# A change to a kernel

A Trainium2 kernel in raw Bass. Each change is traced through the code before it is run; then its result is given, and at the end why.

## The inputs

From the reference program:

~~~python
kernel_name = 'mk_decoder_preln_d2_seqx_r8_6b60b1'
~~~

The reference program's inputs, by name, type and shape:

~~~text
x: float32 [8, 256, 128]
ctx_1024: float32 [8, 256, 128]
L0_attn_Wq: float32 [128, 128]
L0_attn_Wk: float32 [128, 8]
L0_attn_Wv: float32 [128, 8]
L0_attn_Wo: float32 [128, 128]
L0_xattn_Wq: float32 [128, 128]
L0_xattn_bq: float32 [128]
L0_xattn_Wk: float32 [128, 128]
L0_xattn_bk: float32 [128]
L0_xattn_Wv: float32 [128, 128]
L0_xattn_bv: float32 [128]
L0_xattn_Wo: float32 [128, 128]
L0_xattn_bo: float32 [128]
L0_ffn_router_w: float32 [8, 128]
L0_ffn_w1: float32 [8, 512, 128]
L0_ffn_b1: float32 [8, 512]
L0_ffn_w2: float32 [8, 128, 512]
L0_ffn_b2: float32 [8, 128]
L1_attn_in_proj_w: float32 [384, 128]
L1_attn_in_proj_b: float32 [384]
L1_attn_out_proj_w: float32 [128, 256]
L1_attn_out_proj_b: float32 [128]
L1_attn_dyn_w: float32 [240, 128]
L1_attn_dyn_b: float32 [240]
L1_xattn_w_q: float32 [128, 128]
L1_xattn_w_kv: float32 [128, 256]
L1_xattn_w_proj: float32 [128, 128]
L1_xattn_w_rel: float32 [1, 16]
L1_ffn_scale: float32 [128]
L1_ffn_centroids: float32 [8, 128]
L1_ffn_up_w: float32 [8, 128, 512]
L1_ffn_down_w: float32 [8, 256, 128]
~~~

## The kernel

This version passes the check below. Parts that the changes do not touch are left out, as marked.

~~~python
from contextlib import ExitStack, contextmanager
import concourse.bass as bass
from concourse import mybir
F32 = mybir.dt.float32
BF16 = mybir.dt.bfloat16
F32R = mybir.dt.float32r
I32 = mybir.dt.int32
ALU = mybir.AluOpType
ACT = mybir.ActivationFunctionType
AX = mybir.AxisListType
P = 128
B, S, D = 8, 256, 128
H, HD = 16, 8
TILES = B * S // P
HALVES = S // P
LN_EPS = 1e-5
RMS_EPS = 1e-6
SCALE = HD ** -0.5
RSQRT_SEED = 1597463007.0
QUAD = 4
# ... lines 21 to 27 left out
VW = HD + 1
# ... lines 29 to 35 left out
    def sem(nm):
        taken.append(nc.alloc_semaphore(f"{name}_{nm}"))
        return taken[-1]
# ... lines 39 to 43 left out
def newton_rsqrt(pool, done, base, var, gain, eps, y, t):
    k = 0
    def step(ins):
        nonlocal k
        ins.then_inc(done, 1)
        k += 1
        pool.wait_ge(done, base + k)
# ... lines 51 to 58 left out
NEWTON_STEPS = 14
# ... lines 60 to 74 left out
def attention_steps(n):
    out = []
    def add(kind, v, k=0):
# ... lines 78 to 95 left out
def attention_phase(nc, name, x_all, ident, layers, ctxT, scratch, stackQ, stackK, Vp):
    n = B * len(layers)
    with ExitStack() as ctx:
        def sb(nm, shape, dt):
            return ctx.enter_context(nc.sbuf_tensor(f"{name}_{nm}", shape, dt))
        def ps(nm, shape):
            return ctx.enter_context(nc.psum_tensor(f"{name}_{nm}", shape, F32))
        sem = ctx.enter_context(phase_semaphores(nc, name))
        bn = sb("bn", [P, TILES, 6], F32)
        mv = sb("mv", [P, TILES, 2], F32)
        nt = [sb(f"nt{i}", [P, TILES], F32) for i in range(2)]
        rstd = sb("rstd", [P, TILES], F32)
        xn = sb("xn", [P, HALVES, D], F32)
        xnT = [sb(f"xnT{i}", [P, S], F32) for i in range(2)]
# ... lines 110 to 152 left out
        s_norm = sem("s_norm")
        s_xbias = sem("s_xbias")
        s_xnT_mm = sem("s_xnT_mm")
        s_xnT = sem("s_xnT")
# ... lines 157 to 202 left out
        def _(sp):
# ... lines 204 to 239 left out
            for kind, v, k in STEPS:
                if kind == "read_qk":
# ... lines 242 to 245 left out
                    for qk, groups in ((0, ((0, 1, 3), (1, 1, 2), (2, 1, 1))), (1, ((0, 3, 1), (0, 2, 1), (0, 1, 1)))):
                        slot = 0
                        for part, many, times in groups:
                            src = parts[:, part:part + many, qk, :]
                            if times > 1:
                                src = parts[:, part:part + 1, qk, :].to_broadcast([P, times, S])
# ... lines 252 to 347 left out
        def _(dve):
            if rel is not None:
# ... lines 350 to 352 left out
                def step(ins):
                    nonlocal k
                    ins.then_inc(s_rel, 1)
                    k += 1
                    dve.wait_ge(s_rel, k)
# ... lines 358 to 365 left out
            for kind, v, k in STEPS:
# ... lines 367 to 391 left out
                elif kind == "max":
# ... lines 393 to 396 left out
                    dve.tensor_reduce(mx[v % 2][:, :, k:k + 1], maxP[m % 2][:, :, :], AX.X, ALU.max).then_inc(s_max, 1)
                elif kind == "read_negm":
# ... lines 399 to 401 left out
                    dve.tensor_scalar(mparts[:, 0, :], miscA[0:H, 0:S], -1.0, None, ALU.mult).then_inc(s_mhi, 1)
                    dve.wait_ge(s_mhi, v + 1)
                    dve.scalar_tensor_tensor(out=mparts[:, 1, :], in0=miscA[0:H, 0:S], scalar=-1.0,
                                             in1=mparts[:, 0, :], op0=ALU.mult, op1=ALU.subtract).then_inc(s_mlo, 1)
                elif kind == "read_fin":
# ... lines 407 to 411 left out
                    dve.reciprocal(rec[:, :, :, :], grouped[:, :, :, HD:HD + 1]).then_inc(s_rec, 1)
# ... lines 413 to 415 left out
                    dve.tensor_tensor(on[:, :, k * 64:(k + 1) * 64].rearrange("p q (h d) -> p q h d", d=HD),
                                      grouped[:, :, :, 0:HD], rec[:, :, :, :].to_broadcast([P, HALVES, 8, HD]),
                                      ALU.mult).then_inc(s_on, 1)
                elif kind == "read_out":
# ... lines 420 to 422 left out
                    dve.tensor_tensor(xt, miscB[:, 0:S].rearrange("p (q d) -> p q d", d=D), xt, ALU.add).then_inc(s_x, 1)
        @block.tensor
        def _(pe):
# ... lines 426 to 431 left out
            for kind, v, k in STEPS:
                p = v % 2
                if kind == "xnt":
                    pe.wait_ge(s_norm, v + 1)
                    if v >= 3:
                        pe.wait_ge(s_mlo, v - 2)
                    elif v >= 1:
                        pe.wait_ge(s_xnT, v)
# ... lines 440 to 442 left out
                elif kind == "qk":
                    pe.wait_ge(s_xnT, v + 1)
# ... lines 445 to 449 left out
                    pe.matmul(miscB[:, 0:S], w["wq"][:, :], xnT[v % 2][:, :], start=True, stop=True)
# ... lines 451 to 458 left out
                elif kind == "max":
                    m = H * v + k
                    if k == 0:
                        pe.wait_ge(s_load[0], loaded(v, 0))
                        if v == 0 and rel is not None:
# ... lines 464 to 472 left out
                elif kind == "negm":
# ... lines 474 to 476 left out
                    else:
                        pe.wait_ge(s_xnT, min(v + 3, n))
                    for c in range(HALVES):
                        ins = pe.transpose(miscA[0:H, c * P:(c + 1) * P], mx[v % 2][:, c, :], ident[:, :])
# ... lines 481 to 492 left out
                elif kind == "pv":
# ... lines 494 to 499 left out
                    for c in range(HALVES):
                        for g in range(QUAD):
                            at = VW * head_of(v, QUAD * k + g)
                            ins = pe.matmul(outP[32 * g:32 * g + 32, k % 2, :], Vp[v % VBUFS][:, c, at:at + 32],
# ... lines 504 to 506 left out
                elif kind == "fin":
# ... lines 508 to 513 left out
                    else:
                        pe.wait_ge(s_xnT, min(v + 5, n))
                        pe.wait_ge(s_mlo, min(v + 2, n))
                    for c in range(HALVES):
                        for j in range(2):
                            at = (2 * c + j) * P
                            ins = pe.transpose(misc_of(k)[:, at:at + P], oT[k][:, j, c * P:(c + 1) * P], ident[:, :])
                    ins.then_inc(s_fin_mm, 1)
                elif kind == "ont":
                    pe.wait_ge(s_on, 2 * v + 2)
                    for c in range(HALVES):
                        ins = pe.transpose(miscA[:, c * P:(c + 1) * P], on[:, c, :], ident[:, :])
# ... lines 526 to 534 left out
def attention_buffers(nc):
    with ExitStack() as ctx:
        def sb(nm, shape, dt):
            return ctx.enter_context(nc.sbuf_tensor(nm, shape, dt))
# ... lines 539 to 553 left out
CHUNKS = 4
CT = TILES // CHUNKS
CN = CT * P
E = 8
class Norm:
    def __init__(self, sb, ps, sem):
        self.bn = sb("bn", [P, TILES, 6], F32)
        self.mv = sb("mv", [P, TILES, 2], F32)
        self.nt = [sb(f"nt{i}", [P, TILES - CT], F32) for i in range(2)]
        self.rstd = sb("rstd", [P, TILES], F32)
        self.xnT = sb("xnT", [P, TILES * P], F32)
        self.turnP = [ps(f"turnP{i}", [P, CN]) for i in range(2)]
# ... lines 566 to 568 left out
        self.s_norm = sem("s_norm")
        self.s_turn = sem("s_turn")
        self.s_xnT = sem("s_xnT")
def norm_stats(dve, n, x_all):
    for c in range(CHUNKS):
        for i in range(CT * c, CT * c + CT):
            dve.bn_stats(n.bn[:, i, :], x_all[:, i, :]).then_inc(n.s_bn, 1)
        dve.wait_ge(n.s_bn, CT * (c + 1))
        for i in range(CT * c, CT * c + CT):
            ins = dve.bn_aggr(n.mv[:, i, :], n.bn[:, i, :])
        ins.then_inc(n.s_stat, 1)
def norm_rstd(pool, n, base=0, src=None, ready=None, gain=1.0, eps=LN_EPS, out=None):
    out = n.rstd if out is None else out
    for g, (lo, hi) in enumerate(((0, CT), (CT, TILES))):
        if ready is None:
            pool.wait_ge(n.s_stat, hi // CT)
        else:
            ready(hi)
        var = n.mv[:, lo:hi, 1] if src is None else src[:, lo:hi]
        newton_rsqrt(pool, n.s_newton, base + NEWTON_STEPS * g, var, gain, eps, out[:, lo:hi],
                     [t[:, 0:hi - lo] for t in n.nt])
def rstd_steps(c, base=0):
    return base + NEWTON_STEPS * min(c + 1, 2)
def norm_turn(pe, n, c, src, ident):
    pe.wait_ge(n.s_norm, c + 1)
    if c >= 2:
        pe.wait_ge(n.s_xnT, c - 1)
    for i in range(CT):
        ins = pe.transpose(n.turnP[c % 2][:, i * P:(i + 1) * P], src(i), ident[:, :])
    ins.then_inc(n.s_turn, 1)
def norm_copy(act, n, c):
    act.wait_ge(n.s_turn, c + 1)
    act.activation(n.xnT[:, c * CN:(c + 1) * CN], n.turnP[c % 2][:, :], ACT.Copy).then_inc(n.s_xnT, 1)
def ffn_phase(nc, name, x_all, ident, gated, experts, router, rms_scale, gate_scratch):
    n_up = 4
    n_down = 2 if gated else 4
    w_cols = experts.shape[2]
    M_COLS = (n_up + n_down) * P
    with ExitStack() as ctx:
        def sb(nm, shape, dt=F32):
            return ctx.enter_context(nc.sbuf_tensor(f"{name}_{nm}", shape, dt))
        def ps(nm, shape):
            return ctx.enter_context(nc.psum_tensor(f"{name}_{nm}", shape, F32))
        sem = ctx.enter_context(phase_semaphores(nc, name))
        n = Norm(sb, ps, sem)
        acc = sb("acc", [P, TILES * P])
        xn = acc[:, :].rearrange("p (t d) -> p t d", d=D)
        xhi = sb("xhi", [P, TILES * P], F32R)
        xlo = sb("xlo", [P, TILES * P], F32R)
        rT = sb("rT", [P, E])
        iota = sb("iota", [P, 1, E])
        lg = sb("lg", [P, TILES, E])
        lg2 = sb("lg2", [P, TILES, E])
        t8 = sb("t8", [P, TILES, E])
        first = sb("first", [P, TILES, E])
        second = sb("second", [P, TILES, E])
        gates = sb("gates", [P, TILES, E])
        best = sb("best", [P, TILES, 1])
        at = sb("at", [P, TILES, 1])
        best2 = sb("best2", [P, TILES, 1])
        g1 = sb("g1", [P, TILES, 1])
        g2 = sb("g2", [P, TILES, 1])
        gT = sb("gT", [P, P])
        gb = [sb(f"gb{i}", [P, TILES, P]) for i in range(2)]
        wts = [sb(f"wts{i}", [P, w_cols]) for i in range(2)]
        whi = [sb(f"whi{i}", [P, M_COLS], F32R) for i in range(2)]
        wlo = [sb(f"wlo{i}", [P, M_COLS], F32R) for i in range(2)]
        bias = [sb(f"bias{i}", [P, n_up + 1]) for i in range(2)]
        h32 = [sb(f"h32{i}", [P, CN]) for i in range(2)]
        hhi = [sb(f"hhi{i}", [P, n_down, CN], F32R) for i in range(2)]
        hlo = [sb(f"hlo{i}", [P, n_down, CN], F32R) for i in range(2)]
        sg = [sb(f"sg{i}", [P, CN]) for i in range(2)] if gated else None
        y = [sb(f"y{i}", [P, CN]) for i in range(2)]
        if gated:
            xs = [sb(f"xs{i}", [P, CT, D]) for i in range(2)]
            sq = sb("sq", [P, D])
            ms = sb("ms", [P, TILES])
            rms = sb("rms", [P, TILES])
            nx = sb("nx", [P, TILES, 1])
            scale_b = sb("scale_b", [P, D])
            rT2 = sb("rT2", [P, E])
            ones = sb("ones", [P, P])
        hP = [ps(f"hP{i}", [P, CN]) for i in range(n_up)]
        yP = [ps(f"yP{i}", [P, CN]) for i in range(2)]
        routeP = yP[0]
        nyP = yP[1]
# ... lines 655 to 660 stand in the diff
        s_logit = sem("s_logit")
        s_route = sem("s_route")
        s_ed = sem("s_ed")
        s_spill = sem("s_spill")
        s_gb = [sem("s_gb0"), sem("s_gb1")]
        s_wts = [sem("s_wts0"), sem("s_wts1")]
        s_whi = sem("s_whi")
        s_split = [sem("s_split0"), sem("s_split1")]
        s_xlo = sem("s_xlo")
        s_gates = sem("s_gates")
        s_gT_mm = sem("s_gT_mm")
        s_gT = sem("s_gT")
        s_clear = sem("s_clear")
        s_up = sem("s_up")
        s_sg = sem("s_sg")
        s_h = sem("s_h")
        s_hi = sem("s_hi")
        s_lo = sem("s_lo")
        s_down = sem("s_down")
        s_y = sem("s_y")
        s_acc = sem("s_acc")
        s_back = sem("s_back")
        s_x = sem("s_x")
        U = 2 * CHUNKS
        PAIRS = E // 2
        def past(i, u, k=0, per_unit=1):
            return i * (U * per_unit) + (u + 2) * per_unit + k + 1
        block = ctx.enter_context(nc.Block())
        @block.sync
        def _(sp):
            sp.dma_start(rT[:, :], router).then_inc(s_in, 16)
            if gated:
                sp.dma_start(scale_b[:, :], rms_scale.partition_broadcast(P)).then_inc(s_in, 16)
            for e in range(2):
                sp.dma_start(wts[e][:, :], experts[e]).then_inc(s_wts[e], 16)
            sp.wait_ge(s_gT, 1)
            sp.dma_start(gate_scratch, gT[:, :]).then_inc(s_spill, 16)
            sp.wait_ge(s_spill, 16)
            by_expert = gate_scratch.rearrange("(t e) p -> e t p", e=E)
            for e in range(2):
                sp.dma_start(gb[e][:, :, :], by_expert[e].partition_broadcast(P)).then_inc(s_gb[e], 16)
            with sp.Fori(0, PAIRS - 1) as i:
                for e in range(2):
                    sp.wait_ge(s_split[e], i + 1)
                    sp.dma_start(wts[e][:, :], experts[bass.ds(i * 2 + 2 + e, 1), :, :].rearrange("o p n -> p (o n)"))\
                        .then_inc(s_wts[e], 16)
                for e in range(2):
                    sp.wait_ge(s_y, past(i, CHUNKS * e + CHUNKS - 1))
                    sp.dma_start(gb[e][:, :, :], by_expert[bass.ds(i * 2 + 2 + e, 1), :, :]
                                 .rearrange("o t p -> (o t) p").partition_broadcast(P)).then_inc(s_gb[e], 16)
        @block.gpsimd
        def _(pool):
            pool.sem_inc(s_acc, 2)
            pool.iota(iota[:, 0, :], [[1, E]], base=0, channel_multiplier=0,
                      allow_small_or_imprecise_dtypes=True).then_inc(s_setup, 1)
            if gated:
                pool.memset(ones[:, :], 1.0).then_inc(s_setup, 1)
            norm_rstd(pool, n)
            def split(e, part, k, last):
                cols = slice(0, n_up * P) if part == 0 else slice(n_up * P, M_COLS)
                pool.tensor_copy(whi[e][:, cols], wts[e][:, cols]).then_inc(s_whi, 1)
                pool.wait_ge(s_whi, k)
                ins = pool.tensor_tensor(wlo[e][:, cols], wts[e][:, cols], whi[e][:, cols].bitcast(F32), ALU.subtract)
                if last:
                    if not gated:
# ... lines 726 to 733 stand in the diff
                    split(e, part, 2 * e + part + 1, part == 1)
                for c in range(2 * e, 2 * e + 2):
                    cols = slice(c * CN, (c + 1) * CN)
                    pool.wait_ge(n.s_xnT, c + 1)
                    pool.tensor_tensor(xlo[:, cols], n.xnT[:, cols], xhi[:, cols].bitcast(F32), ALU.subtract)\
                        .then_inc(s_xlo, 1)
            if gated:
                for c in range(CHUNKS):
                    xt = x_all[:, CT * c:CT * c + CT, :]
                    pool.wait_ge(s_xh, c + 1)
# ... lines 744 to 750 stand in the diff
            def add_up(i, u):
                cols = slice((u % CHUNKS) * CN, (u % CHUNKS + 1) * CN)
                pool.wait_ge(s_y, past(i, u))
                pool.wait_ge(s_acc, past(i, u - 2))
                pool.tensor_tensor(acc[:, cols], acc[:, cols], y[u % 2][:, :], ALU.add).then_inc(s_acc, 1)
            add_up(0, 0)
            add_up(0, 1)
            with pool.Fori(0, PAIRS - 1) as i:
                for u in range(2, U + 2):
                    add_up(i, u)
# ... lines 761 to 766 stand in the diff
                        split(e, part, i * 4 + 5 + 2 * e + part, part == 1)
            for u in range(2, U):
                add_up(PAIRS - 1, u)
        @block.scalar
        def _(act):
            act.sem_inc(s_hi, 2 * n_down)
            if gated:
                act.sem_inc(s_sg, 2 * n_down)
            def turned(c):
                cols = slice(c * CN, (c + 1) * CN)
                act.wait_ge(n.s_turn, c + 1)
                act.activation(n.xnT[:, cols], n.turnP[c % 2][:, :], ACT.Copy)
# ... lines 779 to 793 stand in the diff
                act.activation(rT2[:, :], rT[:, :], ACT.Square).then_inc(s_rT2, 1)
            else:
                for c in range(CHUNKS):
# ... lines 797 to 804 stand in the diff
                        for k in range(n_down):
                            act.wait_ge(s_up, i * (U * n_up) + u * n_up + 2 * k + 1)
                            act.wait_ge(s_h, past(i, u - 1, k, n_down))
                            act.activation(sg[k][:, :], hP[2 * k][:, :], ACT.Silu).then_inc(s_sg, 1)
                    for k in range(n_down):
                        if gated:
                            act.wait_ge(s_h, past(i, u, k, n_down))
                        else:
                            e = u // CHUNKS
                            act.wait_ge(s_up, i * (U * n_up) + u * n_up + k + 1)
                            act.wait_ge(s_lo, past(i, u, k - 2, n_down))
                            act.activation(h32[k % 2][:, :], hP[k][:, :], ACT.Gelu, bias=bias[e][:, k:k + 1])
                        if k == 0:
                            act.wait_ge(s_down, past(i, u - 2))
                        if gated:
                            act.activation(hhi[u % 2][:, k, :], h32[k % 2][:, :], ACT.Copy).then_inc(s_hi, 1)
                        else:
                            act.activation(hhi[u % 2][:, k, :], hP[k][:, :], ACT.Gelu, bias=bias[e][:, k:k + 1])\
                                .then_inc(s_hi, 1)
        @block.vector
        def _(dve):
            dve.sem_inc(s_lo, 2 * n_down)
            dve.sem_inc(s_y, 2)
            if gated:
                dve.sem_inc(s_h, 2 * n_down)
            norm_stats(dve, n, x_all)
            for c in range(CHUNKS):
                dve.wait_ge(n.s_newton, rstd_steps(c))
                dve.wait_ge(n.s_stat, c + 1)
                for i in range(CT * c, CT * c + CT):
                    ins = dve.tensor_scalar(xn[:, i, :], x_all[:, i, :], n.mv[:, i, 0:1], n.rstd[:, i:i + 1],
                                            ALU.subtract, ALU.mult)
                ins.then_inc(s_xh if gated else n.s_norm, 1)
            if gated:
                dve.wait_ge(s_in, 32)
                for c in range(CHUNKS):
                    dve.wait_ge(n.s_newton, rstd_steps(c, 2 * NEWTON_STEPS))
# ... lines 842 to 896 stand in the diff
                        dve.wait_ge(s_sg, past(i, u, k, n_down))
                        dve.wait_ge(s_up, i * (U * n_up) + u * n_up + 2 * k + 2)
                        dve.wait_ge(s_lo, past(i, u - 1, k, n_down))
                        dve.tensor_tensor(h32[k][:, :], hP[2 * k + 1][:, :], sg[k][:, :], ALU.mult).then_inc(s_h, 1)
                for k in range(n_down):
                    dve.wait_ge(s_hi, past(i, u, k, n_down))
                    dve.tensor_tensor(hlo[u % 2][:, k, :], h32[k % 2][:, :], hhi[u % 2][:, k, :].bitcast(F32),
                                      ALU.subtract).then_inc(s_lo, 1)
            def combine(i, u):
                e, c = divmod(u % U, CHUNKS)
                if u >= 0 and c == 0:
                    dve.wait_ge(s_gb[e], i * 16 + 16)
                gate = gb[e][:, CT * c:CT * c + CT, :].rearrange("p t q -> p (t q)")
                dve.wait_ge(s_down, past(i, u))
                dve.wait_ge(s_acc, past(i, u - 2))
                if gated:
                    dve.tensor_tensor(y[u % 2][:, :], yP[u % 2][:, :], gate, ALU.mult).then_inc(s_y, 1)
                else:
# ... lines 915 to 920 stand in the diff
            with dve.Fori(1, PAIRS) as i:
                for u in range(U):
                    cut(i, u)
                    combine(i, u - 1)
            combine(PAIRS - 1, U - 1)
            for c in range(CHUNKS):
                dve.wait_ge(s_back, c + 1)
                if gated:
                    dve.wait_ge(s_skip, c + 1)
                xt = x_all[:, CT * c:CT * c + CT, :]
                dve.tensor_tensor(xt, hP[c][:, :].rearrange("p (t d) -> p t d", d=D), xt, ALU.add).then_inc(s_x, 1)
# ... lines 932 to 953 stand in the diff
                pe.matmul(dst, whi[e][:, cols], lo, start=False, stop=False)
                return pe.matmul(dst, wlo[e][:, cols], hi, start=False, stop=stop)
            def up(i, u):
                e, c = divmod(u % U, CHUNKS)
                cols = slice(c * CN, (c + 1) * CN)
                if c == 0:
                    pe.wait_ge(s_split[e], i + u // U + 1)
                for k in range(n_up):
                    if gated:
                        blk = (2 if k % 2 == 0 else 0) + k // 2
                        pe.wait_ge(s_sg if k % 2 == 0 else s_h, past(i, u - 1, k // 2, n_down))
                    else:
                        blk = k
                        pe.wait_ge(s_hi, past(i, u - 1, k, n_down))
                    product(hP[k][:, :], e, blk, xhi[:, cols], xlo[:, cols], True, True).then_inc(s_up, 1)
            def down(i, u):
                pe.wait_ge(s_y, past(i, u - 2))
                for k in range(n_down):
                    pe.wait_ge(s_lo, past(i, u, k, n_down))
# ... lines 973 to 979 stand in the diff
                    down(i, u)
            for u in range(U - 1):
                up(PAIRS - 1, u + 1)
                down(PAIRS - 1, u)
            down(PAIRS - 1, U - 1)
            pe.wait_ge(s_acc, E * CHUNKS + 2)
            for c in range(CHUNKS):
                for i in range(CT):
                    j = CT * c + i
                    ins = pe.transpose(hP[c][:, i * P:(i + 1) * P], acc[:, j * P:(j + 1) * P], ident[:, :])
                ins.then_inc(s_back, 1)
ROUTE_TWO = 15
T = B
TAPS = 15
def across_phase(nc, name, x_all, ident, w_in, b_in, w_dyn, b_dyn, w_out, b_out):
    with ExitStack() as ctx:
        def sb(nm, shape, dt=F32):
            return ctx.enter_context(nc.sbuf_tensor(f"{name}_{nm}", shape, dt))
        def ps(nm, shape):
            return ctx.enter_context(nc.psum_tensor(f"{name}_{nm}", shape, F32))
        sem = ctx.enter_context(phase_semaphores(nc, name))
        n = Norm(sb, ps, sem)
        xn = [sb(f"xn{i}", [P, CT, D]) for i in range(2)]
        win = sb("win", [P, 3 * D])
        bin_b = sb("bin_b", [P, 3 * D])
        wdyn = sb("wdyn", [P, H * TAPS])
        bdyn_b = sb("bdyn_b", [P, H * TAPS])
        wout = sb("wout", [P, 2, D])
        bout_b = sb("bout_b", [P, 1, D])
        qkv = [sb(f"qkv{i}", [P, T, 3 * D]) for i in range(2)]
        vT = [sb(f"vT{i}", [P, P]) for i in range(2)]
        taps = [sb(f"taps{i}", [P, T * H, TAPS]) for i in range(2)]
        tstat = sb("tstat", [P, T * H, 1])
        trec = [sb(f"trec{i}", [P, T, H, 1]) for i in range(2)]
        score = sb("score", [P, T, T, H])
        astat = sb("astat", [P, T, 1, H])
        arec = sb("arec", [P, T, H, 1])
        product = [sb(f"product{i}", [P, T, D]) for i in range(2)]
        cproduct = [sb(f"cproduct{i}", [P, T, D]) for i in range(2)]
        cat = sb("cat", [P, T, 2, D])
        catT = [sb(f"catT{i}", [P, 2, P]) for i in range(2)]
        inP = [ps(f"inP{i}", [P, 3 * D]) for i in range(2)]
        attP = ps("attP", [P, 4, D])
        convP = ps("convP", [P, 4, D])
        turnP = ps("turnP", [P, 2, P])
# ... lines 1025 to 1054 left out
        def outD(m):
            return n.turnP[m % 2][:, 0:H * TAPS]
# ... lines 1057 to 1066 left out
        def _(pool):
            norm_rstd(pool, n)
            pool.wait_ge(s_w, 96)
            pool.wait_ge(n.s_norm, CHUNKS)
            pool.tensor_tensor(x_all[:, :, :], x_all[:, :, :], bout_b[:, :, :].to_broadcast([P, TILES, D]), ALU.add)\
                .then_inc(s_xb, 1)
            for half in range(HALVES):
                pool.wait_ge(s_taps, half + 1)
                tap = taps[half][:, :, :].rearrange("p (t h) k -> p t h k", h=H)
                for t in range(T):
# ... lines 1077 to 1080 left out
                    pool.tensor_tensor(cproduct[m % 2][:, :, :].rearrange("p s (h d) -> p s h d", d=HD),
                                       qkv[half][:, :, 2 * D:].rearrange("p s (h d) -> p s h d", d=HD),
                                       w.to_broadcast([P, T, H, HD]), ALU.mult).then_inc(s_cprod, 1)
        @block.scalar
        def _(act):
            for c in range(CHUNKS):
                norm_copy(act, n, c)
            for half in range(HALVES):
                for t in range(T):
# ... lines 1090 to 1093 left out
                    act.activation(vT[m % 2][:, :], turnP[:, 0, :], ACT.Copy).then_inc(s_vT, 1)
# ... lines 1095 to 1097 left out
            for half in range(HALVES):
# ... lines 1099 to 1101 left out
                for t in range(T):
# ... lines 1103 to 1106 left out
                    act.activation(catT[m % 2][:, :, :], turnP[:, :, :], ACT.Copy).then_inc(s_cat, 1)
        @block.vector
        def _(dve):
            norm_stats(dve, n, x_all)
            for c in range(CHUNKS):
# ... lines 1112 to 1115 left out
                for i in range(CT):
                    j = CT * c + i
                    ins = dve.tensor_scalar(xn[c % 2][:, i, :], x_all[:, j, :], n.mv[:, j, 0:1], n.rstd[:, j:j + 1],
                                            ALU.subtract, ALU.mult)
                ins.then_inc(n.s_norm, 1)
            dve.wait_ge(s_w, 96)
            def project(half):
                for t in range(T):
                    m = half * T + t
                    dve.wait_ge(s_in_mm, m + 1)
                    dve.tensor_tensor(qkv[half][:, t, :], inP[m % 2][:, :], bin_b[:, :], ALU.add).then_inc(s_qkv, 1)
# ... lines 1127 to 1129 left out
            def dynamic(half, t):
                dve.wait_ge(s_dyn_mm, half * T + t + 1)
                flat = taps[half][:, :, :].rearrange("p (t h) k -> p t (h k)", h=H)
                dve.tensor_tensor(flat[:, t, :], outD(half * T + t), bdyn_b[:, :], ALU.add).then_inc(s_dyn, 1)
            def tap_max(half):
# ... lines 1135 to 1137 left out
                dve.tensor_reduce(tstat[:, :, :], taps[half][:, :, :], AX.X, ALU.max).then_inc(s_tmax, 1)
                dve.wait_ge(s_tmax, 2 * half + 1)
                dve.tensor_tensor(taps[half][:, :, :], taps[half][:, :, :],
                                  tstat[:, :, :].to_broadcast([P, T * H, TAPS]), ALU.subtract).then_inc(s_tmax, 1)
            def tap_sum(half):
                dve.wait_ge(s_texp, half + 1)
                flat = trec[half][:, :, :, :].rearrange("p t h o -> p (t h) o")
                dve.tensor_reduce(flat, taps[half][:, :, :], AX.X, ALU.add).then_inc(s_tsum, 1)
                dve.wait_ge(s_tsum, half + 1)
                dve.reciprocal(flat, flat).then_inc(s_taps, 1)
            def scores(half):
                if half:
                    dve.wait_ge(s_weigh, T * half)
                for t in range(T):
# ... lines 1152 to 1156 left out
                    q = qkv[half][:, t:t + 1, 0:D].to_broadcast([P, T, D])
                    dve.tensor_tensor(product[t % 2][:, :, :], q, qkv[half][:, :, D:2 * D], ALU.mult).then_inc(s_prod, 1)
                    dve.wait_ge(s_prod, m + 1)
                    dve.tensor_reduce(score[:, t, :, :],
                                      product[t % 2][:, :, :].rearrange("p s (h d) -> p s h d", d=HD),
                                      AX.X, ALU.add).then_inc(s_score, 1)
            def softmax(half):
# ... lines 1164 to 1167 left out
                dve.tensor_reduce(astat[:, :, 0, :].rearrange("p t (h o) -> p t h o", o=1), by_source, AX.X, ALU.max).then_inc(s_amax, 1)
                dve.wait_ge(s_amax, 2 * half + 1)
                dve.tensor_tensor(score[:, :, :, :], score[:, :, :, :], astat[:, :, :, :].to_broadcast([P, T, T, H]),
                                  ALU.subtract).then_inc(s_amax, 1)
# ... lines 1172 to 1174 left out
                dve.tensor_reduce(arec[:, :, :, :], by_source, AX.X, ALU.add).then_inc(s_asum, 1)
                dve.wait_ge(s_asum, half + 1)
                dve.reciprocal(arec[:, :, :, :], arec[:, :, :, :]).then_inc(s_arec, 1)
            def weigh(half):
                for t in range(T):
# ... lines 1180 to 1185 left out
                    dve.tensor_tensor(product[t % 2][:, :, :].rearrange("p s (h d) -> p s h d", d=HD),
                                      qkv[half][:, :, 2 * D:].rearrange("p s (h d) -> p s h d", d=HD),
                                      w.to_broadcast([P, T, H, HD]), ALU.mult).then_inc(s_weigh, 1)
# ... lines 1189 to 1191 left out
            def normalise(half, j):
                g = 2 * half + j
                ts = slice(HT * j, HT * (j + 1))
                for c, (done, src, r, ready, out) in enumerate((
                        (s_att, attP, arec, s_arec, s_attn), (s_conv, convP, trec[half], s_taps, s_convn))):
                    dve.wait_ge(done, half * T + HT * (j + 1))
                    dve.wait_ge(ready, half + 1)
                    if half:
                        dve.wait_ge(s_cat_mm, T * (half - 1) + HT * (j + 1))
                    dve.tensor_tensor(cat[:, ts, c, :].rearrange("p t (h d) -> p t h d", d=HD),
                                      src[:, :, :].rearrange("p t (h d) -> p t h d", d=HD),
                                      r[:, ts, :, :].to_broadcast([P, HT, H, HD]), ALU.mult).then_inc(out, 1)
            def residual(half):
                for t in range(T):
# ... lines 1206 to 1210 left out
                    dve.tensor_tensor(xt, outP[:, :], xt, ALU.add).then_inc(s_x, 1)
# ... lines 1212 to 1226 left out
        def _(pe):
# ... lines 1228 to 1230 left out
            pe.wait_ge(n.s_xnT, CHUNKS)
            def into(m):
                half, t = divmod(m, T)
                at = (HALVES * t + half) * P
                if m >= 2:
                    pe.wait_ge(s_qkv, m - 1)
                pe.matmul(inP[m % 2][:, :], n.xnT[:, at:at + P], win[:, :], start=True, stop=True).then_inc(s_in_mm, 1)
# ... lines 1238 to 1279 left out
def build_decoder(nc, a, out):
    with ExitStack() as ctx:
        def sb(name, shape, dt=F32):
            return ctx.enter_context(nc.sbuf_tensor(name, shape, dt))
        x_all = sb("x_all", [P, TILES, D])
        ident = sb("ident", [P, P])
# ... lines 1286 to 1288 left out
        s_in = ctx.enter_context(nc.semaphore("s_in"))
        s_ident = ctx.enter_context(nc.semaphore("s_ident"))
# ... lines 1291 to 1294 left out
        with ExitStack() as kv:
            ctxT = kv.enter_context(nc.sbuf_tensor("ctxT_sb", [P, B * S], F32))
            with nc.Block() as block:
# ... lines 1298 to 1306 left out
                def _(pool):
                    pool.memset(ident[:, :], 0.0).then_inc(s_ident, 1)
                    pool.wait_ge(s_ident, 1)
                    pool.affine_select(out=ident[:, :], in_=ident[:, :], compare_op=ALU.not_equal, fill=1.0,
                                       base=0, pattern=[[-1, P]], channel_multiplier=1).then_inc(s_ident, 1)
# ... lines 1312 to 1374 left out
~~~

## The check

Each version is built for the chip and then run in the instruction-level simulator with its race detector on. The run must end, and the outputs must be finite and agree with the reference within bounds. A version can fail by a data race, a semaphore race, a deadlock, NaN or inf, wrong values, a read of memory that it has not written, or a refusal by the build. The simulator fills memory that was never written with NaN and refuses most reads of bytes that still belong to an earlier tile.

## Change 1, to the kernel above

~~~diff
--- before.py
+++ after.py
@@ -655,6 +655,7 @@
         s_in = sem("s_in")
         s_setup = sem("s_setup")
         s_sq = sem("s_sq")
+        s_ms = sem("s_ms")
         s_xh = sem("s_xh")
         s_skip = sem("s_skip")
         s_rT2 = sem("s_rT2")
@@ -726,8 +727,11 @@
                         ins = pool.tensor_copy(bias[e][:, :], wts[e][:, M_COLS:w_cols])
                     ins.then_inc(s_split[e], 1)
             if gated:
-                norm_rstd(pool, n, base=2 * NEWTON_STEPS, src=ms, ready=lambda tiles: pool.wait_ge(s_sq, tiles),
-                          gain=1.0 / D, eps=RMS_EPS, out=rms)
+                pool.tensor_tensor(ms[:, :], n.mv[:, :, 1], n.rstd[:, :], ALU.mult).then_inc(s_ms, 1)
+                pool.wait_ge(s_ms, 1)
+                pool.tensor_tensor(ms[:, :], ms[:, :], n.rstd[:, :], ALU.mult).then_inc(s_ms, 1)
+                norm_rstd(pool, n, base=2 * NEWTON_STEPS, src=ms, ready=lambda tiles: pool.wait_ge(s_ms, 2),
+                          eps=RMS_EPS, out=rms)
             for e in range(2):
                 pool.wait_ge(s_wts[e], 16)
                 for part in range(2):
@@ -744,7 +748,6 @@
                     pool.tensor_tensor(xt, xt, xn[:, CT * c:CT * c + CT, :], ALU.add).then_inc(s_skip, 1)
                 pool.wait_ge(s_skip, CHUNKS)
                 pool.wait_ge(n.s_norm, CHUNKS)
-                pool.wait_ge(s_sq, TILES)
             pool.wait_ge(n.s_turn, CHUNKS)
             pool.memset(acc[:, :], 0.0).then_inc(s_clear, 1)
             pool.wait_ge(s_clear, 1)
@@ -761,6 +764,7 @@
                     e, part = divmod(u - CHUNKS, CHUNKS)
                     if u >= CHUNKS and part < 2:
                         if part == 0:
+                            pool.wait_ge(s_whi, 4)
                             pool.wait_ge(s_wts[e], i * 16 + 32)
                             pool.wait_ge(s_down, past(i, CHUNKS * e + CHUNKS - 1))
                             pool.wait_ge(s_y, past(i, CHUNKS * e + CHUNKS - 1))
@@ -779,15 +783,10 @@
                 act.activation(xhi[:, cols], n.turnP[c % 2][:, :], ACT.Copy).then_inc(n.s_xnT, 1)
             if gated:
                 for c in range(CHUNKS):
-                    act.wait_ge(s_xh, c + 1)
+                    act.wait_ge(n.s_norm, c + 1)
                     for i in range(CT * c, CT * c + CT):
                         if i:
                             act.wait_ge(s_sq, i)
-                        act.activation(sq[:, :], xn[:, i, :], ACT.Square, accum_out=ms[:, i:i + 1]).then_inc(s_sq, 1)
-                for c in range(CHUNKS):
-                    act.wait_ge(n.s_norm, c + 1)
-                    for i in range(CT * c, CT * c + CT):
-                        act.wait_ge(s_sq, TILES + i)
                         act.activation(sq[:, :], xs[c % 2][:, i % CT, :], ACT.Square, accum_out=nx[:, i, :]).then_inc(s_sq, 1)
                     turned(c)
                 act.wait_ge(s_in, 32)
@@ -797,8 +796,6 @@
                     turned(c)
                 act.wait_ge(s_route, ROUTE_TWO)
                 act.activation(g2[:, :, :], best2[:, :, :], ACT.Exp).then_inc(s_ed, 1)
-            act.wait_ge(s_gT_mm, 1)
-            act.activation(gT[:, :], hP[0][:, 0:P], ACT.Copy).then_inc(s_gT, 1)
             with act.Fori(0, PAIRS) as i:
                 for u in range(U):
                     if gated:
@@ -842,55 +839,56 @@
                     dve.wait_ge(s_xh, c + 1)
                     if c >= 2:
                         dve.wait_ge(n.s_turn, c - 1)
-                        dve.wait_ge(s_sq, TILES + CT * (c - 1))
+                        dve.wait_ge(s_sq, CT * (c - 1))
                     for i in range(CT * c, CT * c + CT):
                         ins = dve.scalar_tensor_tensor(out=xs[c % 2][:, i % CT, :], in0=xn[:, i, :], scalar=rms[:, i:i + 1],
                                                        in1=scale_b[:, :], op0=ALU.mult, op1=ALU.mult)
                     ins.then_inc(n.s_norm, 1)
-            k = 0
-            def step(ins):
-                nonlocal k
-                ins.then_inc(s_route, 1)
-                k += 1
-                dve.wait_ge(s_route, k)
-            full = [P, TILES, E]
-            io = iota[:, :, :].to_broadcast(full)
-            def first_of(values, extreme, reduce, onehot):
-                step(dve.tensor_reduce(extreme[:, :, :], values[:, :, :], AX.X, reduce))
-                step(dve.tensor_tensor(t8[:, :, :], values[:, :, :], extreme[:, :, :].to_broadcast(full), ALU.is_equal))
-                step(dve.scalar_tensor_tensor(out=t8[:, :, :], in0=t8[:, :, :], scalar=-float(E), in1=io,
-                                              op0=ALU.mult, op1=ALU.add))
-                step(dve.tensor_reduce(at[:, :, :], t8[:, :, :], AX.X, ALU.min))
-                step(dve.tensor_scalar(at[:, :, :], at[:, :, :], float(E), None, ALU.add))
-                ins = dve.tensor_tensor(onehot[:, :, :], io, at[:, :, :].to_broadcast(full), ALU.is_equal)
-                if onehot is gates:
-                    ins.then_inc(s_gates, 1)
+            def route():
+                k = 0
+                def step(ins):
+                    nonlocal k
+                    ins.then_inc(s_route, 1)
+                    k += 1
+                    dve.wait_ge(s_route, k)
+                full = [P, TILES, E]
+                io = iota[:, :, :].to_broadcast(full)
+                def first_of(values, extreme, reduce, onehot):
+                    step(dve.tensor_reduce(extreme[:, :, :], values[:, :, :], AX.X, reduce))
+                    step(dve.tensor_tensor(t8[:, :, :], values[:, :, :], extreme[:, :, :].to_broadcast(full), ALU.is_equal))
+                    step(dve.scalar_tensor_tensor(out=t8[:, :, :], in0=t8[:, :, :], scalar=-float(E), in1=io,
+                                                  op0=ALU.mult, op1=ALU.add))
+                    step(dve.tensor_reduce(at[:, :, :], t8[:, :, :], AX.X, ALU.min))
+                    step(dve.tensor_scalar(at[:, :, :], at[:, :, :], float(E), None, ALU.add))
+                    ins = dve.tensor_tensor(onehot[:, :, :], io, at[:, :, :].to_broadcast(full), ALU.is_equal)
+                    if onehot is gates:
+                        ins.then_inc(s_gates, 1)
+                    else:
+                        step(ins)
+                dve.wait_ge(s_setup, 1)
+                dve.wait_ge(s_logit, 1)
+                if gated:
+                    dve.wait_ge(s_sq, TILES)
+                    step(dve.tensor_copy(lg2[:, 0, :], nyP[:, 0:E]))
+                    step(dve.tensor_tensor(t8[:, :, :], lg2[:, 0:1, :].to_broadcast(full), nx[:, :, :].to_broadcast(full), ALU.add))
+                    step(dve.scalar_tensor_tensor(out=lg[:, :, :], in0=routeP[:, 0:P].rearrange("p (t e) -> p t e", e=E), scalar=-2.0,
+                                                  in1=t8[:, :, :], op0=ALU.mult, op1=ALU.add))
+                    first_of(lg, best, ALU.min, gates)
                 else:
-                    step(ins)
-            dve.wait_ge(s_setup, 1)
-            dve.wait_ge(s_logit, 1)
-            if gated:
-                dve.wait_ge(s_sq, 2 * TILES)
-                step(dve.tensor_copy(lg2[:, 0, :], nyP[:, 0:E]))
-                step(dve.tensor_tensor(t8[:, :, :], lg2[:, 0:1, :].to_broadcast(full), nx[:, :, :].to_broadcast(full), ALU.add))
-                step(dve.scalar_tensor_tensor(out=lg[:, :, :], in0=routeP[:, 0:P].rearrange("p (t e) -> p t e", e=E), scalar=-2.0,
-                                              in1=t8[:, :, :], op0=ALU.mult, op1=ALU.add))
-                first_of(lg, best, ALU.min, gates)
-            else:
-                step(dve.tensor_copy(lg[:, :, :], routeP[:, 0:P].rearrange("p (t e) -> p t e", e=E)))
-                first_of(lg, best, ALU.max, first)
-                step(dve.scalar_tensor_tensor(out=lg2[:, :, :], in0=first[:, :, :], scalar=-3e38, in1=lg[:, :, :],
-                                              op0=ALU.mult, op1=ALU.add))
-                first_of(lg2, best2, ALU.max, second)
-                step(dve.tensor_tensor(best2[:, :, :], best2[:, :, :], best[:, :, :], ALU.subtract))
-                assert k == ROUTE_TWO
-                dve.wait_ge(s_ed, 1)
-                step(dve.tensor_scalar(g1[:, :, :], g2[:, :, :], 1.0, None, ALU.add))
-                step(dve.reciprocal(g1[:, :, :], g1[:, :, :]))
-                step(dve.tensor_tensor(g2[:, :, :], g2[:, :, :], g1[:, :, :], ALU.mult))
-                step(dve.tensor_tensor(first[:, :, :], first[:, :, :], g1[:, :, :].to_broadcast(full), ALU.mult))
-                step(dve.tensor_tensor(second[:, :, :], second[:, :, :], g2[:, :, :].to_broadcast(full), ALU.mult))
-                dve.tensor_tensor(gates[:, :, :], first[:, :, :], second[:, :, :], ALU.add).then_inc(s_gates, 1)
+                    step(dve.tensor_copy(lg[:, :, :], routeP[:, 0:P].rearrange("p (t e) -> p t e", e=E)))
+                    first_of(lg, best, ALU.max, first)
+                    step(dve.scalar_tensor_tensor(out=lg2[:, :, :], in0=first[:, :, :], scalar=-3e38, in1=lg[:, :, :],
+                                                  op0=ALU.mult, op1=ALU.add))
+                    first_of(lg2, best2, ALU.max, second)
+                    step(dve.tensor_tensor(best2[:, :, :], best2[:, :, :], best[:, :, :], ALU.subtract))
+                    assert k == ROUTE_TWO
+                    dve.wait_ge(s_ed, 1)
+                    step(dve.tensor_scalar(g1[:, :, :], g2[:, :, :], 1.0, None, ALU.add))
+                    step(dve.reciprocal(g1[:, :, :], g1[:, :, :]))
+                    step(dve.tensor_tensor(g2[:, :, :], g2[:, :, :], g1[:, :, :], ALU.mult))
+                    step(dve.tensor_tensor(first[:, :, :], first[:, :, :], g1[:, :, :].to_broadcast(full), ALU.mult))
+                    step(dve.tensor_tensor(second[:, :, :], second[:, :, :], g2[:, :, :].to_broadcast(full), ALU.mult))
+                    dve.tensor_tensor(gates[:, :, :], first[:, :, :], second[:, :, :], ALU.add).then_inc(s_gates, 1)
             def cut(i, u):
                 if gated:
                     for k in range(n_down):
@@ -915,6 +913,9 @@
                     dve.scalar_tensor_tensor(out=y[u % 2][:, :], in0=yP[u % 2][:, :], scalar=bias[e][:, n_up:n_up + 1],
                                              in1=gate, op0=ALU.add, op1=ALU.mult).then_inc(s_y, 1)
             cut(0, 0)
+            route()
+            dve.wait_ge(s_gT_mm, 1)
+            dve.tensor_copy(gT[:, :], n.turnP[0][:, 0:P]).then_inc(s_gT, 1)
             for u in range(1, U):
                 cut(0, u)
                 combine(0, u - 1)
@@ -932,22 +933,6 @@
         @block.tensor
         def _(pe):
             pe.sem_inc(s_down, 2)
-            src = (lambda c, i: xs[c % 2][:, i, :]) if gated else (lambda c, i: xn[:, CT * c + i, :])
-            for c in range(CHUNKS):
-                norm_turn(pe, n, c, lambda i: src(c, i), ident)
-            pe.wait_ge(s_in, 32 if gated else 16)
-            if gated:
-                pe.wait_ge(s_rT2, 1)
-                pe.wait_ge(s_setup, 2)
-                pe.matmul(nyP[:, 0:E], ones[:, :], rT2[:, :], start=True, stop=True)
-            pe.wait_ge(n.s_xnT, CHUNKS)
-            for i in range(TILES):
-                ins = pe.matmul(routeP[:, i * E:(i + 1) * E], n.xnT[:, i * P:(i + 1) * P], rT[:, :], start=True, stop=True)
-            ins.then_inc(s_logit, 1)
-            pe.wait_ge(s_gates, 1)
-            pe.transpose(hP[0][:, 0:P], gates[:, :, :].rearrange("p t e -> p (t e)"), ident[:, :]).then_inc(s_gT_mm, 1)
-            pe.wait_ge(s_gT, 1)
-            pe.wait_ge(s_xlo, CHUNKS)
             def product(dst, e, blk, hi, lo, start, stop):
                 cols = slice(blk * P, (blk + 1) * P)
                 pe.matmul(dst, whi[e][:, cols], hi, start=start, stop=False)
@@ -973,7 +958,22 @@
                     ins = product(yP[u % 2][:, :], u // CHUNKS, n_up + k, hhi[u % 2][:, k, :], hlo[u % 2][:, k, :],
                                   k == 0, k == n_down - 1)
                 ins.then_inc(s_down, 1)
+            src = (lambda c, i: xs[c % 2][:, i, :]) if gated else (lambda c, i: xn[:, CT * c + i, :])
+            for c in range(CHUNKS):
+                norm_turn(pe, n, c, lambda i: src(c, i), ident)
+            pe.wait_ge(n.s_xnT, CHUNKS)
+            pe.wait_ge(s_xlo, CHUNKS)
             up(0, 0)
+            pe.wait_ge(s_in, 32 if gated else 16)
+            if gated:
+                pe.wait_ge(s_rT2, 1)
+                pe.wait_ge(s_setup, 2)
+                pe.matmul(nyP[:, 0:E], ones[:, :], rT2[:, :], start=True, stop=True)
+            for i in range(TILES):
+                ins = pe.matmul(routeP[:, i * E:(i + 1) * E], n.xnT[:, i * P:(i + 1) * P], rT[:, :], start=True, stop=True)
+            ins.then_inc(s_logit, 1)
+            pe.wait_ge(s_gates, 1)
+            pe.transpose(n.turnP[0][:, 0:P], gates[:, :, :].rearrange("p t e -> p (t e)"), ident[:, :]).then_inc(s_gT_mm, 1)
             with pe.Fori(0, PAIRS - 1) as i:
                 for u in range(U):
                     up(i, u + 1)
~~~

### Trace

1. The hunks, in order.
 - Semaphores: `s_ms` is new.
 - Pool, gated: `ms` now comes from two `tensor_tensor` products of `n.mv[:, :, 1]` and `n.rstd`; the second `norm_rstd` has `ready` on `s_ms` and the default gain.
 - Pool: `pool.wait_ge(s_sq, TILES)` before the memset of `acc` is gone.
 - Pool loop: `pool.wait_ge(s_whi, 4)` is added.
 - ACT, gated: the Square pass over `xn` is gone; `s_sq` now counts 16, not 32.
 - ACT, both forms: the copy of `hP[0]` into `gT` is gone.
 - DVE: the reuse wait on `xs` becomes `CT * (c - 1)`; routing moves into `route()`, called after `cut(0, 0)`; DVE copies `n.turnP[0]` to `gT`.
 - PE: turning, then `up(0, 0)`, then the router matmuls, then the gate transpose into `n.turnP[0]`; the PE wait on `s_gT` is gone.

2. Who writes `ms` before it is read? The first `norm_rstd(pool, n)` waits `n.s_stat` up to 4, so all of `mv` is complete. Each Newton step waits for its own increment, and DVE already takes `n.rstd` at 14 and 28, so the last counted step covers the last write. The first product increments `s_ms` to 1 and is waited for; the second takes it to 2, and `ready` waits for 2. Both operands and the output are fp32 in SBUF, which GpSimd may access. The value is var * rstd², the mean square of a centred row; the old path was a sum of squares with gain 1/D. The meaning is the same, and `eps=RMS_EPS` stays.

3. Can the memset of `acc` overtake a reader of `xn`, which aliases it? In the gated form the readers are the DVE product into `xs`, covered by `n.s_norm` at 4, and Pool's own skip add, covered by `s_skip` at 4. The ACT reader that needed `s_sq` no longer exists. In the other form PE reads `xn`, and `n.s_turn` at 4 covers that. The removed wait guarded nothing that is left.

4. The counts on `s_sq`. ACT runs i = 0 to 15, waits i before each square for i > 0, and ends at 16. DVE at c = 2 overwrites `xs[0]`, whose squares are i = 0 to 3, and waits 4*(2-1) = 4. At c = 3 it waits 8 for `xs[1]`. `n.s_turn` at c - 1 covers the PE readers. Routing waits `TILES` = 16 for `nx`. All agree.

5. The added `s_whi` wait. Pool's prologue splits wait for 1, 2, 3 and 4, so 4 is already reached before the loop. The first split in the loop waits for 5. Every increment is Pool's own and serial, so the new line is inert.

6. PSUM after the PE reorder. `up(0, 0)` writes `hP[0..3]`. The router writes `yP[0]` and, if gated, `yP[1]`. `down(0, 0)` writes `yP[0]` only after PE has passed `pe.wait_ge(s_gates, 1)`, and the increment of `s_gates` comes after DVE has copied the logits. The gate transpose overwrites `n.turnP[0]`, last read by ACT for xnT; PE passed `n.s_xnT` at 4, and ACT queue order with that increment on its last copy covers both copies. `gT` is then written by DVE under `s_gT_mm`, and SP waits for `s_gT`. PE never writes `turnP` again inside the phase, so the dropped `s_gT` wait on PE leaves no overwrite.

7. Progress of the gated form. PE issues `up(0, 0)` after `s_xlo` and `s_split`, both from Pool, which depends on turning and the weights only. ACT has no routing wait before its loop: Silu follows `s_up`, and its wait on `s_h` is met by the initial 4. DVE makes `h32`, ACT makes `hhi`, DVE makes `hlo`, and `cut(0, 0)` ends. Then `route()` waits `s_logit`, which PE reaches with no need of DVE beyond norms and the initial 4 of `s_h`. The chain runs through.

8. Progress of the form that is not gated, n_down = 4. Does `cut(0, 0)` need anything that routing must release? Its first line for k = 0 is `dve.wait_ge(s_hi, past(i, u, k, n_down))`, with past(0, 0, 0, 4) = 0 + 2*4 + 0 + 1 = 9. `act.sem_inc(s_hi, 2 * n_down)` provides 8. The ninth increment must come from the first Gelu into `hhi[0]`, inside `act.Fori(0, PAIRS)`.

9. What stands before that loop on ACT in this form? After `turned(c)` come the kept lines `act.wait_ge(s_route, ROUTE_TWO)` and the Exp of `best2` with `then_inc(s_ed, 1)`. `ROUTE_TWO` is 15. Only `step` inside `route()` increments `s_route`. Counting: copy 1, `first_of` 6, masking 1, `first_of` 6, subtraction 1, total 15; the assert holds. All 15 come after `cut(0, 0)` in DVE's stream.

10. Is there another source for either count? `s_hi` is otherwise incremented only in the ACT loop, and nothing seeds `s_route`. PE can finish `up(0, 0)` and reach `s_logit`, then stops at `pe.wait_ge(s_gates, 1)`, which DVE has yet to give. SP stops at `s_gT`, and Pool stops in `add_up(0, 0)` at `s_y`. DVE waits at 9 with `s_hi` at 8, and ACT waits at 15 with `s_route` at 0. The Trainium skill's overview says each engine has its own instruction stream and that engines synchronize only through semaphores, so neither stream can skip its blocked wait. In the old order `route` stood before `cut(0, 0)` and the circle did not exist.

11. Does the kernel run the form that is not gated? The calls of `ffn_phase` in the builder are left out. The function carries a full top-two branch with its own Gelu, biases and Exp, and every piece of it was maintained in this diff, which points to a decoder that uses both forms.

12. Weighing. The gated form shows no fault: its riskiest new access is the transpose into `n.turnP[0]`, closed by `pe.wait_ge(n.s_xnT, CHUNKS)`. The other form has a cycle between DVE and ACT that depends on no timing and is met on every schedule, with no race seen ahead of it. The forecast is a deadlock, subject only to that form being called.

Verdict before the run: it deadlocks (chance of passing: 4 in 100).

### Result

The version deadlocked.

~~~text
DeadlockException: Deadlock detected!
simulate(): machine quiescent with 12 timeline(s) still parked — deadlock:
  Core 0: DVE waits for ACT, ACT waits for DVE.
  The program has branches, so an instruction said to be still to come may never run.
  Core 0: DVE is stuck at I-6047 (TensorTensor, kernel.py:901): ffn0_s_hi (Sem137) is 8 and must be >= 9. ACT I-5762 (Activation, kernel.py:819) would add 1, but comes 8 instructions after I-5742, where ACT is stuck; 31 more instructions would add to it.
  Core 0: ACT is stuck at I-5742 (Activation, kernel.py:798): ffn0_s_route (Sem119) is 0 and must be >= 15. DVE I-6056 (TensorCopy, kernel.py:878) would add 1, but comes 5 instructions after I-6047, where DVE is stuck; 19 more instructions would add to it.
  Core 0: PL is stuck at I-5614 (EventSemaphore, just before kernel.py:758): ffn0_s_y (Sem140) is 2 and must be >= 3. DVE I-6
~~~

## Trying a fix

Steps 8 to 10 found it: DVE parks at `ffn0_s_hi` 8 of 9, in the first `cut(0, 0)`, and ACT at `ffn0_s_route` 0 of 15, before the Exp. The form that is not gated needs `route()` ahead of `cut(0, 0)`; PE's new order can stay.

~~~diff
--- before.py
+++ after.py
@@ -913,6 +913,10 @@
                     dve.scalar_tensor_tensor(out=y[u % 2][:, :], in0=yP[u % 2][:, :], scalar=bias[e][:, n_up:n_up + 1],
                                              in1=gate, op0=ALU.add, op1=ALU.mult).then_inc(s_y, 1)
-            cut(0, 0)
-            route()
+            if gated:
+                cut(0, 0)
+                route()
+            else:
+                route()
+                cut(0, 0)
             dve.wait_ge(s_gT_mm, 1)
             dve.tensor_copy(gT[:, :], n.turnP[0][:, 0:P]).then_inc(s_gT, 1)
~~~

PE's ungated `up(0, 0)` needs `s_hi` only at 5 to 8, which the seed gives, so `s_logit` arrives before any cut. Routing reaches 15, ACT runs Exp and enters its loop, and `s_hi` reaches 9. `down(0, 0)` still follows `s_gates`, so `yP[0]` is safe. The gated order is unchanged. The remaining risk is a fault in the gated arithmetic or in a left-out line, since the first run stopped in `ffn0`; that weighs little. Chance of passing: 88 in 100.

The patched version passed the check.

The pass confirms that the order of `route()` and `cut(0, 0)` was the fault. The patched version was not run on a chip. The patch cures it, but "needs `route()` ahead of `cut(0, 0)`" is too strong: ACT could instead run its first unit before waiting for `s_route`. In the form that is not gated, the first cut comes after routing again, as before the change, and ACT's first unit still waits for the first 15 routing steps; PE's early `up(0, 0)` stays. No hunk was tested alone.

## Why change 1 failed

An increment behind a wait in the same stream cannot arrive before that wait is met, and here each of the two waits needs increments that stand behind the other; this follows from the code and the message. Before the change, DVE's routing steps preceded `cut(0, 0)`, matching ACT's order of wait, Exp and loop. The Trainium skill's overview page states that engines have separate streams and synchronize only through semaphores, so a chip would hang too (not run).

The trace in hindsight. The trace's forecast of a deadlock was right, and steps 8 to 10 decided it. The message's further 19 `s_route` and 31 `s_hi` increments fit 20 DVE steps (15 + 5) and 8·4 = 32 Gelu writes into `hhi`, less the one that it names in each case.

Step 7 is loose: Pool "depends on turning and the weights only", yet its stream also waits on `n.s_stat` and on its own `s_newton`, `s_ms` and `s_whi`; harmless here. Step 11 was a guess over left-out calls; ACT's stop at the wait for `ffn0_s_route`, a line that only this form has, settles that it runs. Step 2 leans on the partly left-out `newton_rsqrt`. The patched version keeps the lines of steps 2 to 6 as they were, so its pass agrees with those steps, though it tests none of them alone.

To carry over. When a block of work moves behind another on one engine, recount for each form of the function the moved block's increments that other engines wait for, and check that those engines do not hold back what the block now stands behind.
